# A change to a kernel

A Trainium2 kernel in raw Bass. Each change is traced through the code before it is run; then its result is given, and at the end why.

## The inputs

From the reference program:

~~~python
kernel_name = 'mk_early_fusion_d1_tok_img1024_r4_c27348'
~~~

The reference program's inputs, by name, type and shape:

~~~text
x: float32 [4, 512, 256, 4]
txt: float32 [4, 77, 256]
L0_tok_weight: float32 [256, 4]
L0_tok_weighted_sum: float32 [256, 256]
L0_attn_gate_w1: float32 [256, 64]
L0_attn_gate_b1: float32 [64]
L0_attn_gate_w2: float32 [64, 32]
L0_attn_gate_b2: float32 [32]
L0_attn_U_w: float32 [256, 32]
L0_attn_V_w: float32 [256, 32]
L0_attn_conv_w: float32 [256, 3]
L0_attn_out_w: float32 [32, 256]
L0_attn_out_b: float32 [256]
L0_ffn_rhs: float32 [256, 256]
~~~

## The kernel

This version passes the check below. Parts that the changes do not touch are left out, as marked.

~~~python
from contextlib import ExitStack
import concourse.bass as bass
from concourse import mybir
P = 128
F32 = mybir.dt.float32
F32R = mybir.dt.float32r
BF16 = mybir.dt.bfloat16
I16 = mybir.dt.int16
ALU = mybir.AluOpType
ACT = mybir.ActivationFunctionType
AX_X = mybir.AxisListType.X
LN_EPS = 1e-5
INT8_MAX = 127.0
SCALE_FLOOR = 1e-12
ROUND = 12582912.0
STEP = 16
GROUP_AT = dict(
    stats=(2, 7, 14, 25, 32, 43, 53, 60),
    rstd=(0, 4, 9, 16, 23, 32, 40, 47),
    norm=(4, 13, 23, 36, 45, 60, 71, 79),
    turn=(193, 322, 433, 593, 674, 817, 1009, 1017),
    move=(6, 16, 26, 38, 50, 62, 76, 82),
    hidden=(225, 369, 465, 625, 753, 849, 1012, 1021),
    relu=(11, 20, 34, 41, 57, 65, 81, 84),
    sums=(9, 16, 26, 34, 48, 52, 62, 67),
    gates=(-1, 371, -1, 641, -1, 881, -1, 1023),
    sigmoid=(-1, 21, -1, 44, -1, 67, -1, 86),
    gated=(-1, 10, -1, 24, -1, 39, -1, 54),
    high=(24, 25, 46, 48, 69, 70, 89, 90),
    low=(19, 20, 36, 38, 54, 57, 69, 72),
    mid=(8, 19, 27, 40, 58, 63, 78, 83),
    tap0=(10, 15, 23, 33, 45, 50),
    tap2=(11, 18, 27, 35, 49, 51),
    chip_high0=(-1, 1, 5),
    chip_high1=(-1, 2, 7),
    chip_low0=(-1, 1, 5),
    chip_low1=(-1, 3, 8),
    cast=(-1, -1, -1, 1, 3, 8, 15, 22),
    negate0=(-1, -1, -1, 10, 17, 29, 43, 59),
    add0=(-1, -1, -1, 5, 7, 14, 27, 33),
    negate1=(-1, -1, -1, 14, 22, 35, 49, 61),
    add1=(-1, -1, -1, 6, 11, 17, 28, 35),
)
ITEM_AT = dict(
    put=(-1, -1, 33, -1, -1, 56, -1, -1, 75, -1, -1, 93),
    conv=(449, 451, 561, 689, 690, 755, 929, 1015, 1019, 1024, 1028, 1031),
    mix=(450, 452, 577, 691, 694, 756, 930, 1016, 1020, 1025, 1029, 1034),
    stats=(21, 22, 29, 39, 40, 46, 56, 64, 65, 71, 76, 79),
    rstd=(12, 13, 26, 36, 37, 38, 46, 56, 58, 60, 67, 68),
    centre=(28, 31, 37, 51, 53, 64, 72, 85, 87, 94, 98, 101),
    keep=(30, 32, 39, 52, 54, 66, 74, 91, 92, 96, 100, 102),
    scale=(28, 30, 31, 41, 44, 58, 59, 68, 70, 74, 78, 81),
    round=(18, 21, 25, 31, 44, 45, 50, 55, 61, 62, 66, 70),
    lscale=(19, 20, 29, 42, 43, 48, 53, 57, 59, 65, 69, 71),
    turn=(626, 673, 693, 754, 1010, 1014, 1022, 1026, 1032, 1037, 1041, 1045),
    ints=(42, 47, 55, 73, 77, 80, 88, 95, 97, 99, 103, 104),
    product=(657, 692, 757, 1011, 1013, 1018, 1027, 1030, 1035, 1039, 1043, 1046),
    out=(37, 42, 47, 61, 63, 66, 73, 75, 77, 80, 82, 83),
    fin=(30, 34, 41, 49, 51, 52, 63, 64),
)
TXT_AT = dict(turn=289, hidden=321, gates=337, stats=4, uv=13, norm=9, move=12, relu=15,
              sigmoid=18, rstd=2)
RHS_AT = dict(turn=370, low=0, round=12, out=17, fold=24, fold_low=55, high=0, fold_high=68)
DIAG_AT = 3
WARM_AT = {1033: 1, 1036: 1, 1038: 1, 1040: 2, 1042: 2, 1044: 2, 1047: 5, 1048: 7, 1049: 2, 1050: 1, 1051:
           1, 1052: 1}
FIN_ON_DVE = 8
PLAIN = 1
BY_DMA = 3
RING = 3
X_SLOTS = 3
WARM_FIRST = 4
def early_fusion_kernel(nc, x0, x, ws, wt, txt, par, rhs, out, B, HI, T, D, ND, GH, R):
    CB = D // P
    KC = CB * ND
    L = HI + T
    PAIR = 2 * P
    HALVES = HI // PAIR
    GROUPS = B * HALVES
    ITEMS_PER_B = HALVES + 1
    ITEMS = B * ITEMS_PER_B
    TB = B * T
    assert HALVES == 2 and CB == 2 and KC == 8 and ND == 4 and GH + 2 * R == P
    C_WCAT = 0
    C_CONV = C_WCAT + CB * P
    C_OUTB = C_CONV + CB * 3
    C_B1 = C_OUTB + CB
    C_B2 = C_B1 + 1
    C_W2 = C_B2 + 1
    C_OUTW = C_W2 + P
    PAR = C_OUTW + D
    def item(j):
        b, i = divmod(j, ITEMS_PER_B)
        return b, i, (2 if i < HALVES else 1), (P if i < HALVES else T)
    LAST = ITEMS - ITEMS_PER_B
    TAPS_ON_PE = GROUPS - HALVES
    PLACES = max(max(places) for table in (GROUP_AT, ITEM_AT) for places in table.values()) + 1
    def groups(place, stage):
        return [g for g, at in enumerate(GROUP_AT[stage]) if at == place]
    def items(place, stage):
        return [j for j, at in enumerate(ITEM_AT[stage]) if at == place]
    RANGES = [(0, PAIR - 1), (PAIR - 1, L)]
    GLOB_RANGES = [(0, PAIR), (PAIR, L)]
    with ExitStack() as ctx:
        def sb(name, shape, dt=F32):
            return ctx.enter_context(nc.sbuf_tensor(name, shape, dt))
        def sem(name):
            return ctx.enter_context(nc.semaphore(name))
# ... lines 109 to 126 left out
        mv1 = sb("mv1", [P, GROUPS * 2 + B, 3])
        rstd1 = sb("rstd1", [P, GROUPS * 2 + B, 1])
        coef1 = sb("coef1", [P, GROUPS * 2 + B, 2])
        xn = sb("xn", [P, 2, 2, D])
        xnT = sb("xnT", [P, CB, B, L + 2])
# ... lines 132 to 144 left out
        outw3 = sb("outw3", [3 * R, D], F32R)
        stats2 = sb("stats2", [P, ITEMS, 2, 9])
        mv2 = sb("mv2", [P, ITEMS, 2, 2])
        rstd2 = sb("rstd2", [P, ITEMS, 2])
        amax = sb("amax", [P, ITEMS, 2])
        lscale = sb("lscale", [P, ITEMS, 2])
        qmul = sb("qmul", [P, ITEMS, 2])
        xc = sb("xc", [P, 4, 2, D + 1])
        v = sb("v", [P, 2, 2, D], I16)
        qT = sb("qT", [P, 2, CB, PAIR], BF16)
        tmp = sb("tmp", [P, 2, 2, D])
        fin = sb("fin", [P, 4, 2, D])
        rmax = sb("rmax", [P, CB])
        rscale = sb("rscale", [P, CB])
        rinv = sb("rinv", [P, CB])
        qrhs = sb("qrhs", [P, CB, D], BF16)
        rs_row = sb("rs_row", [P, D])
        srhs_high = sb("srhs_high", [P, CB, D], F32R)
        srhs_low = sb("srhs_low", [P, CB, D], F32R)
        qT_wide = sb("qT_wide", [P, 2, CB, PAIR], F32R)
        xn_txt = tmp[0:T, :, :, :].rearrange("p n t d -> p (n t) d")
        vr = fin[:, 0, :, :]
        def bank(name):
            return ctx.enter_context(nc.psum_tensor(name, [P, 512], F32))
        h_ps = [bank(f"h_ps{n}") for n in range(4)]
        xt_ps = bank("xt_ps")
        uvg_ps = bank("uvg_ps")
        qt_ps = bank("qt_ps")
        acc_ps = bank("acc_ps")
        def h_of(g):
            return h_ps[g % 4][:, :].rearrange("p (t c) -> p t c", t=2)
        def h_item(j):
            b, i, _, _ = item(j)
            if i == HALVES and b == B - 2:
                return h_of(HALVES * b)
            if i == HALVES and b == B - 1:
                return h_of(HALVES * b - 1)
            return h_of(HALVES * b + min(i, HALVES - 1))
        def wait_fin(eng, j):
            if j < FIN_ON_DVE:
                eng.wait_ge(fin_pool, j + 1)
            else:
                eng.wait_ge(fin_dve, j - FIN_ON_DVE + 1)
        x_flat = x_sb[:, :, :, :].rearrange("p s k t -> p (s k t)")
        h2 = x_flat[:, X_SLOTS * KC * PAIR - 4 * 2 * D:].rearrange("p (n t d) -> p n t d", n=4, t=2)
        SRHS = X_SLOTS * KC * PAIR - 4 * 2 * D - CB * D
        srhs = x_flat[:, SRHS:SRHS + CB * D].rearrange("p (c d) -> p c d", c=CB)
        xt_v = xt_ps[:, :].rearrange("p (c t) -> p c t", c=CB)
        qt_v = qt_ps[:, :].rearrange("p (c t) -> p c t", c=CB)
        q16_v = qt_ps[:, 0:D].bitcast(BF16).rearrange("p (c t) -> p c t", c=CB)
        v16 = v[:, :, :, :].bitcast(BF16)
        acc_v = acc_ps[:, :].rearrange("p (t c) -> p t c", t=2)
        wcat = par_sb[:, C_WCAT:C_CONV].rearrange("p (c m) -> p c m", c=CB)
        conv_in = par_sb[:, C_CONV:C_OUTB].rearrange("p (c k) -> p c k", c=CB)
        conv = conv_minus
        outb = par_sb[:, C_OUTB:C_B1]
        b1 = par_sb[0:GH, C_B1:C_B1 + 1]
        b2 = par_sb[0:HALVES * R, C_B2:C_B2 + 1]
        w2 = par_sb[:, C_W2:C_OUTW]
        outw = par_sb[0:R, C_OUTW:PAR]
        HID, URO, VRO = slice(0, GH), slice(GH, GH + R), slice(GH + R, P)
        LOADS = [(0, 1, 2, 4, 6, KC), (0, KC // 2, KC)] + [(0, KC // 2, KC)] * (GROUPS - 2)
        x_loaded = [[sem(f"x_loaded{g}_{n}") for n in range(len(LOADS[g]) - 1)] for g in range(BY_DMA)]
        ws_loaded = [sem(f"ws_loaded{c}") for c in range(CB)]
        wt_loaded = sem("wt_loaded")
        wt_spread = sem("wt_spread")
        warm_done = sem("warm_done")
        txt_loaded = sem("txt_loaded")
        par_loaded = sem("par_loaded")
        rhs_loaded = sem("rhs_loaded")
        out_stored = [sem(f"out_stored{n}") for n in range(4)]
        ident_zero = sem("ident_zero")
        ident_ready = sem("ident_ready")
# ... lines 218 to 259 left out
        xnT_ready = sem("xnT_ready")
        uvg_done = sem("uvg_done")
        hid_ready = sem("hid_ready")
        us_ready = sem("us_ready")
        us_txt_ready = sem("us_txt_ready")
        gate_done = sem("gate_done")
        gate_ready = sem("gate_ready")
# ... lines 267 to 282 left out
        qT_ready = sem("qT_ready")
        acc_done = sem("acc_done")
        acc_read = sem("acc_read")
        h2_ready = sem("h2_ready")
        fin_pool = sem("fin_pool")
        fin_dve = sem("fin_dve")
        def load_x(eng, g, n):
            k = slice(LOADS[g][n], LOADS[g][n + 1])
            src = x[g - 1, :, k, :] if g else x0[k, :, :].rearrange("k p t -> p k t")
            eng.dma_start(x_sb[:, g % X_SLOTS, k, :], src).then_inc(x_loaded[g][n], 16)
        HALF_KC = [slice(0, KC // 2), slice(KC // 2, KC)]
        def turn_of(g):
            return 16 * ((g - BY_DMA) // RING + 1)
# ... lines 296 to 298 left out
        def _(sp):
# ... lines 300 to 308 left out
            for j in range(ITEMS):
# ... lines 310 to 312 left out
                dst = out[b, i * PAIR:i * PAIR + nt * rows, :].rearrange("(t p) c -> p t c", t=nt)
                sp.dma_start(dst, src).then_inc(out_stored[j % 4], 16)
            for n in range(4):
                sp.wait_ge(out_stored[n], 16 * (ITEMS // 4))
        @block.gpsimd
        def _(pool):
            steps = [0]
            def then_wait(ins):
                steps[0] += 1
                ins.then_inc(pool_step, 1)
                pool.wait_ge(pool_step, steps[0])
# ... lines 324 to 328 left out
            def rsqrt(out_ap, var_ap, done):
                nc.gpsimd.tensor_tensor(out_ap, var_ap, exponent[0:out_ap.shape[0], 0:out_ap.shape[1]],
                                        ALU.pow).then_inc(done, 1)
            def coefficients(rows, first, n, done):
                rows, which = slice(0, rows), slice(first, first + n)
                nc.gpsimd.tensor_tensor(coef1[rows, which, :], mv1[rows, which, 0:3:2],
                                        rstd1[rows, which, :].broadcast_to([rows.stop, n, 2]),
                                        ALU.mult).then_inc(done, 1)
            def gated(g):
                b = g // HALVES
                if b >= 2:
                    pool.wait_ge(glob_high, 2 * HALVES * (b - 1))
                    pool.wait_ge(glob_low, HALVES * (b - 1))
                pool.wait_ge(gate_ready, b + 1)
                pool.wait_ge(us_ready, HALVES * (b + 1))
                nc.gpsimd.tensor_tensor(glob[:, b % 2, 0:PAIR], gate[:, b % 2, :], us[:, b % 2, :],
                                        ALU.mult).then_inc(glob_ready, 1)
# ... lines 346 to 351 left out
            def load_high(g):
                if g == BY_DMA:
                    pool.wait_ge(x_loaded[BY_DMA - 1][-1], 16)
                if g >= PLAIN + RING:
                    pool.wait_ge(tok_done, g - RING + 1)
                for n, k in enumerate(HALF_KC):
                    nc.gpsimd.dma_start(x_high[:, g % RING, k, :], x[g - 1, :, k, :]).then_inc(high_loaded[g % RING][n],
                                                                                            16)
            def add_x(g, n):
                pool.wait_ge(negated[n], g - BY_DMA + 1)
                nc.gpsimd.dma_start(x_low[:, g % RING, HALF_KC[n], :], x[g - 1, :, HALF_KC[n], :],
                                    accum_op=ALU.add).then_inc(low_ready[g % RING][n], 16)
            for place in range(PLACES):
                for g in groups(place, "cast"):
                    load_high(g)
                for g in groups(place, "add0"):
                    add_x(g, 0)
                for g in groups(place, "add1"):
# ... lines 370 to 376 left out
                for g in groups(place, "rstd"):
# ... lines 378 to 402 left out
                for g in groups(place, "gated"):
                    gated(g)
                for j in items(place, "fin"):
                    if j < FIN_ON_DVE:
                        _, _, nt, rows = item(j)
                        pool.wait_ge(acc_read, j + 1)
                        pool.wait_ge(h2_ready, j + 1)
                        if j >= 4:
                            pool.wait_ge(out_stored[j % 4], 16 * (j // 4))
# ... lines 412 to 414 left out
        def _(act):
# ... lines 416 to 421 left out
            def tap_diags():
                act.wait_ge(par_loaded, 16)
                nc.scalar.activation(conv_minus[:, :, :], conv_in, ACT.Copy, scale=-1.0).then_inc(conv_minus_ready, 1)
                act.wait_ge(conv_minus_ready, 1)
                act.wait_ge(ident_ready, 1)
                nc.scalar.activation(ident16[:, :], ident[:, :], ACT.Copy).then_inc(ident16_ready, 1)
                for c in range(CB):
                    for n, tap in enumerate((0, 2)):
                        last = nc.scalar.activation(tap_diag[:, c, n, :], ident[:, :], ACT.Copy,
                                                    scale=conv[:, c, tap:tap + 1])
                last.then_inc(diag_ready, 1)
            def split_high():
                for k in HALF_KC:
                    act.wait_ge(w_tok_ready, k.stop)
                    nc.scalar.activation(w_high[:, k, :], w_tok[:, k, :], ACT.Copy).then_inc(w_high_ready, 1)
            def chip_high(g, n):
                act.wait_ge(x_loaded[g][n], 16)
                if g - RING >= PLAIN:
                    act.wait_ge(tok_done, g - RING + 1)
                nc.scalar.activation(x_high[:, g % RING, HALF_KC[n], :], x_sb[:, g % X_SLOTS, HALF_KC[n], :],
                                     ACT.Copy).then_inc(chip_high_ready[n], 1)
            def rhs_fold_high():
                act.wait_ge(srhs_ready, 1)
                nc.scalar.activation(srhs_high[:, :, :], srhs[:, :, :], ACT.Copy).then_inc(srhs_rounded, 1)
            def negate(g, n):
                act.wait_ge(high_loaded[g % RING][n], turn_of(g))
                if g >= PLAIN + RING:
                    act.wait_ge(tok_done, g - RING + 1)
                nc.scalar.activation(x_low[:, g % RING, HALF_KC[n], :], x_high[:, g % RING, HALF_KC[n], :], ACT.Copy,
                                     scale=-1.0).then_inc(negated[n], 1)
            def txt_norm():
                act.wait_ge(txt_coef, 1)
                for b in range(B):
                    n = 2 * GROUPS + b
                    last = nc.scalar.activation(xn_txt[:, b, :], txt_sb[:, b, :], ACT.Identity,
                                                scale=coef1[0:T, n, 1:2], bias=coef1[0:T, n, 0:1])
                last.then_inc(txt_normed, 1)
            def txt_move():
                act.wait_ge(txt_turned, 1)
                for c, ps in enumerate((acc_ps, qt_ps)):
                    nc.scalar.activation(xnT[:, c, :, 1 + HI:1 + L],
                                         ps[:, 0:TB].rearrange("p (b t) -> p b t", b=B),
                                         ACT.Copy).then_inc(txt_xnT, 1)
            def txt_relu():
                act.wait_ge(txt_uvg, 1)
                act.wait_ge(par_loaded, 16)
                nc.scalar.activation(hid_txt[:, :], uvg_ps[HID, 0:TB], ACT.Relu, scale=-1.0, bias=b1).then_inc(txt_hid, 1)
            def outw_split():
                act.wait_ge(par_loaded, 16)
                for n in (0, 1):
                    nc.scalar.activation(outw3[n * R:(n + 1) * R, :], outw, ACT.Copy).then_inc(outw_high, 1)
            def txt_sigmoid():
                act.wait_ge(txt_gate_ps, 1)
                nc.scalar.activation(gate_txt[R:2 * R, :], uvg_ps[0:R, 0:TB], ACT.Sigmoid,
                                     bias=b2[0:R, :]).then_inc(txt_gate, 1)
            def put_txt(b):
                j = ITEMS_PER_B * b + HALVES
                act.wait_ge(h2_ready, j if b < B - 2 else j - 1 if b < B - 1 else LAST - 1)
                nc.scalar.activation(h_item(j)[0:T, 0, :], txt_sb[:, b, :], ACT.Copy).then_inc(txt_put, 1)
            def conv_mid(g):
                b, half = divmod(g, HALVES)
                lo, hi = RANGES[half]
                if b >= 2 and half == 0:
                    act.wait_ge(mix_done, ITEMS_PER_B * (b - 1))
                act.wait_ge(xnT_ready, g + 1)
                if half == HALVES - 1:
                    act.wait_ge(txt_xnT, 2)
                for c in range(CB):
                    nc.scalar.activation(convT[:, b % 2, c, lo:hi], xnT[:, c, b, 1 + lo:1 + hi], ACT.Identity,
                                         scale=conv[:, c, 1:2], bias=outb[:, c:c + 1]).then_inc(conv_start, 1)
            for place in range(PLACES):
                for g in groups(place, "move"):
                    b, half = divmod(g, HALVES)
                    act.wait_ge(xt_done, g + 1)
                    nc.scalar.activation(xnT[:, :, b, 1 + half * PAIR:1 + (half + 1) * PAIR], xt_v,
                                         ACT.Copy).then_inc(xnT_ready, 1)
                for g in groups(place, "relu"):
                    act.wait_ge(uvg_done, g + 1)
                    b, half = divmod(g, HALVES)
                    if b >= 2:
                        act.wait_ge(gate_done, b - 1)
                    nc.scalar.activation(hid[half * GH:(half + 1) * GH, b % 2, :], uvg_ps[HID, 0:PAIR], ACT.Relu,
                                         scale=-1.0, bias=b1).then_inc(hid_ready, 1)
                for g in groups(place, "sigmoid"):
                    b = g // HALVES
                    act.wait_ge(gate_done, b + 1)
                    if b >= 2:
                        act.wait_ge(glob_ready, 2 * (b - 1))
                    nc.scalar.activation(gate[:, b % 2, :], xt_ps[0:HALVES * R, 0:PAIR], ACT.Sigmoid,
                                         bias=b2).then_inc(gate_ready, 1)
                for g in groups(place, "high"):
                    b, half = divmod(g, HALVES)
                    lo, hi = GLOB_RANGES[half]
                    act.wait_ge(glob_ready, 2 * b + half + 1)
                    if b >= 2:
                        act.wait_ge(mix_done, ITEMS_PER_B * (b - 1))
                    for n in (half, 2):
                        nc.scalar.activation(glob3[n * R:(n + 1) * R, b % 2, lo:hi],
                                             glob[half * R:(half + 1) * R, b % 2, 0:hi - lo],
                                             ACT.Copy).then_inc(glob_high, 1)
                for j in items(place, "ints"):
                    _, _, nt, rows = item(j)
                    act.wait_ge(qt_done, j + 1)
                    if j >= 2:
                        act.wait_ge(acc_done, j - 1)
                    dst = qT if j < FIN_ON_DVE else qT_wide
                    nc.scalar.activation(dst[:, j % 2, :, 0:nt * rows], q16_v[:, :, 0:nt * rows].bitcast(I16),
                                         ACT.Copy).then_inc(qT_ready, 1)
                for g in groups(place, "norm"):
                    act.wait_ge(coef1_ready, g + 1)
                    if g >= 2:
                        act.wait_ge(xt_done, g - 1)
                    for t in range(2):
                        last = nc.scalar.activation(xn[:, g % 2, t, :], h_of(g)[:, t, :], ACT.Identity,
                                                    scale=coef1[:, 2 * g + t, 1:2], bias=coef1[:, 2 * g + t, 0:1])
                    last.then_inc(xn_ready, 1)
                for j in items(place, "centre"):
                    _, _, nt, rows = item(j)
                    act.wait_ge(var2_ready, j + 1)
                    if j >= 4:
                        act.wait_ge(v_ready, j - 3)
                    for t in range(nt):
                        last = nc.scalar.activation(xc[0:rows, j % 4, t, 0:D], h_item(j)[0:rows, t, :],
                                                    ACT.Identity, scale=-1.0, bias=mv2[0:rows, j, t, 0:1])
                    last.then_inc(xc_ready, 1)
                for j in items(place, "keep"):
                    _, _, nt, rows = item(j)
                    act.wait_ge(var2_ready, j + 1)
                    if j >= 4:
                        wait_fin(act, j - 4)
                    nc.scalar.activation(h2[0:rows, j % 4, 0:nt, :], h_item(j)[0:rows, 0:nt, :],
                                         ACT.Copy).then_inc(h2_ready, 1)
                if place == TXT_AT["norm"]:
                    txt_norm()
                if place == TXT_AT["move"]:
                    txt_move()
                if place == TXT_AT["relu"]:
                    txt_relu()
                if place == TXT_AT["sigmoid"]:
                    txt_sigmoid()
                    outw_split()
                for j in items(place, "put"):
                    put_txt(j // ITEMS_PER_B)
                for g in groups(place, "mid"):
                    conv_mid(g)
                if place == RHS_AT["high"]:
                    split_high()
                if place == RHS_AT["fold_high"]:
                    rhs_fold_high()
                for g in groups(place, "chip_high0"):
                    chip_high(g, 0)
                for g in groups(place, "chip_high1"):
                    chip_high(g, 1)
                for g in groups(place, "negate0"):
                    negate(g, 0)
                for g in groups(place, "negate1"):
                    negate(g, 1)
                if place == DIAG_AT:
                    tap_diags()
        @block.vector
        def _(dve):
            steps = [0]
            def then_wait(ins):
                steps[0] += 1
                ins.then_inc(dve_step, 1)
                dve.wait_ge(dve_step, steps[0])
# ... lines 588 to 599 left out
            for kc in range(KC):
# ... lines 601 to 605 left out
                nc.vector.tensor_tensor(w_tok[:, kc, :], ws_sb[:, c, :], wt_ps[d], ALU.mult).then_inc(w_tok_ready, 1)
            def statistics(stats, mv, src, nt, rows, done):
                for t in range(nt):
                    last = nc.vector.bn_stats(stats[0:rows, t, 0:6], src(t))
                then_wait(last)
                for t in range(nt):
                    last = nc.vector.bn_aggr(mv[0:rows, t, 0:2], stats[0:rows, t, :])
                last.then_inc(done, 1)
            TX = 2 * GROUPS
            def txt_stats():
                dve.wait_ge(txt_loaded, 16)
                statistics(stats1[:, TX:TX + B, :], mv1[:, TX:TX + B, :], lambda b: txt_sb[:, b, :], B, T, txt_var)
            def split_low():
                for n, k in enumerate(HALF_KC):
                    dve.wait_ge(w_high_ready, n + 1)
                    nc.vector.tensor_tensor(w_low[:, k, :], w_tok[:, k, :], w_high[:, k, :].bitcast(F32),
                                            ALU.subtract).then_inc(w_low_ready, 1)
            def chip_low(g, n):
                dve.wait_ge(chip_high_ready[n], g - PLAIN + 1)
                nc.vector.tensor_tensor(x_low[:, g % RING, HALF_KC[n], :], x_sb[:, g % X_SLOTS, HALF_KC[n], :],
                                        x_high[:, g % RING, HALF_KC[n], :].bitcast(F32),
                                        ALU.subtract).then_inc(chip_low_ready[n], 1)
            def rhs_round():
                dve.wait_ge(rhs_loaded, 16)
                then_wait(nc.vector.tensor_reduce(rmax[:, :], rhs_sb[:, :, :], AX_X, ALU.max,
                                                  apply_absolute_value=True))
                then_wait(nc.vector.tensor_scalar(rscale[:, :], rmax[:, :], SCALE_FLOOR, 1.0 / INT8_MAX,
                                                  ALU.max, ALU.mult))
                then_wait(nc.vector.reciprocal(rinv[:, :], rscale[:, :]))
                for c in range(CB):
                    last = nc.vector.tensor_scalar(vr[:, c, :], rhs_sb[:, c, :], rinv[:, c:c + 1], ROUND, ALU.mult,
                                                   ALU.add)
                last.then_inc(rhs_rounded, 1)
            def outw_low():
                dve.wait_ge(outw_high, 2)
                nc.vector.tensor_tensor(outw3[2 * R:3 * R, :], outw, outw3[0:R, :].bitcast(F32), ALU.subtract)
            def txt_uv_out():
                dve.wait_ge(txt_uvg, 1)
                nc.vector.tensor_copy(u_txt[VRO, :], uvg_ps[URO, 0:TB])
                for b in range(B):
                    at = slice(b * T, (b + 1) * T)
                    last = nc.vector.tensor_tensor_scan(sum_txt[VRO, at], ones[VRO, 0:T], uvg_ps[VRO, at], 0.0,
                                                        ALU.mult, ALU.add)
                last.then_inc(txt_uv, 1)
            def rhs_out():
                dve.wait_ge(rhs_turned, 1)
                nc.vector.tensor_scalar(qrhs[:, :, :], qt_v, -ROUND, None, ALU.add)
                nc.vector.tensor_scalar(rs_row[:, :], acc_ps[:, 0:D], -1.0 / INT8_MAX, None,
                                        ALU.mult).then_inc(rhs_ready, 1)
            def rhs_fold():
                dve.wait_ge(rhs_ready, 1)
                for c in range(CB):
                    last = nc.vector.tensor_tensor(srhs[:, c, :], qrhs[:, c, :], rs_row[:, :], ALU.mult)
                last.then_inc(srhs_ready, 1)
            def rhs_fold_low():
                dve.wait_ge(srhs_rounded, 1)
                nc.vector.tensor_tensor(srhs_low[:, :, :], srhs[:, :, :], srhs_high[:, :, :].bitcast(F32),
                                        ALU.subtract).then_inc(srhs_split, 1)
            def scan(b, start, n, vsrc):
                first = csum[VRO, b % 2, start - 1:start] if start else 0.0
                then_wait(nc.vector.tensor_tensor_scan(csum[VRO, b % 2, start:start + n], ones[VRO, 0:n], vsrc,
                                                       first, ALU.mult, ALU.add))
            def conv_tap(g, tap):
                b, half = divmod(g, HALVES)
                lo, hi = RANGES[half]
                for c in range(CB):
                    if tap == 0:
                        dve.wait_ge(conv_start, CB * g + c + 1)
                    else:
                        dve.wait_ge(conv_tap0, CB * g + c + 1)
                    nc.vector.scalar_tensor_tensor(
                        out=convT[:, b % 2, c, lo:hi], in0=xnT[:, c, b, lo + tap:hi + tap],
                        scalar=conv[:, c, tap:tap + 1], in1=convT[:, b % 2, c, lo:hi],
                        op0=ALU.mult, op1=ALU.add).then_inc(conv_tap0 if tap == 0 else conv_ready, 1)
            for place in range(PLACES):
                for g in groups(place, "stats"):
                    dve.wait_ge(tok_done, g + 1)
                    statistics(stats1[:, 2 * g:2 * g + 2, :], mv1[:, 2 * g:2 * g + 2, :],
                               lambda t: h_of(g)[:, t, :], 2, P, var1_ready)
                for j in items(place, "stats"):
                    _, _, nt, rows = item(j)
                    dve.wait_ge(mix_done, j + 1)
                    statistics(stats2[:, j, :, :], mv2[:, j, :, :], lambda t: h_item(j)[0:rows, t, :], nt, rows,
                               var2_ready)
                for g in groups(place, "low"):
                    b, half = divmod(g, HALVES)
                    lo, hi = GLOB_RANGES[half]
# ... lines 693 to 696 left out
                    nc.vector.tensor_tensor(glob3[other, b % 2, lo:hi], glob[own, b % 2, 0:hi - lo],
                                            glob3[own, b % 2, lo:hi].bitcast(F32), ALU.subtract).then_inc(glob_low, 1)
                for j in items(place, "scale"):
                    _, _, nt, rows = item(j)
                    a, qm = (z[0:rows, j, 0:nt] for z in (amax, qmul))
# ... lines 702 to 706 left out
                    nc.vector.reciprocal(qm, a).then_inc(qmul_ready, 1)
                for g in groups(place, "sums"):
                    b, half = divmod(g, HALVES)
                    dve.wait_ge(uvg_done, g + 1)
                    scan(b, half * PAIR, PAIR, uvg_ps[VRO, 0:PAIR])
                    if b >= 2:
                        dve.wait_ge(glob_ready, 2 * (b - 2) + half + 1)
                    nc.vector.tensor_tensor(us[half * R:(half + 1) * R, b % 2, :], uvg_ps[URO, 0:PAIR],
                                            csum[VRO, b % 2, half * PAIR:(half + 1) * PAIR],
                                            ALU.mult).then_inc(us_ready, 1)
                    if half == HALVES - 1:
                        nc.vector.scalar_tensor_tensor(out=us_txt[R:2 * R, b % 2, :], in0=sum_txt[VRO, b * T:(b + 1) * T],
                                                       scalar=csum[VRO, b % 2, HI - 1:HI],
                                                       in1=u_txt[VRO, b * T:(b + 1) * T], op0=ALU.add,
                                                       op1=ALU.mult).then_inc(us_txt_ready, 1)
                for j in items(place, "out"):
                    _, _, nt, rows = item(j)
                    dve.wait_ge(lscale_ready, j + 1)
                    dve.wait_ge(acc_done, j + 1)
                    if j >= FIN_ON_DVE:
                        dve.wait_ge(h2_ready, j + 1)
                        dve.wait_ge(out_stored[j % 4], 16 * (j // 4))
                        for t in range(nt):
                            last = nc.vector.scalar_tensor_tensor(out=fin[0:rows, j % 4, t, :],
                                                                  in0=acc_v[0:rows, t, :],
                                                                  scalar=lscale[0:rows, j, t:t + 1],
                                                                  in1=h2[0:rows, j % 4, t, :], op0=ALU.mult,
                                                                  op1=ALU.add)
                        last.then_inc(fin_dve, 1)
                        continue
                    if j >= 2:
                        wait_fin(dve, j - 2)
                    for t in range(nt):
                        last = nc.vector.scalar_tensor_tensor(out=tmp[0:rows, j % 2, t, :],
                                                              in0=acc_v[0:rows, t, :],
                                                              scalar=lscale[0:rows, j, t:t + 1],
                                                              in1=rs_row[0:rows, :], op0=ALU.mult, op1=ALU.mult)
                    last.then_inc(acc_read, 1)
                for g in groups(place, "tap0"):
                    if g < TAPS_ON_PE:
                        conv_tap(g, 0)
                for g in groups(place, "tap2"):
                    if g < TAPS_ON_PE:
                        conv_tap(g, 2)
                if place == TXT_AT["stats"]:
                    txt_stats()
                if place == TXT_AT["uv"]:
                    txt_uv_out()
                for g in groups(place, "chip_low0"):
                    chip_low(g, 0)
                for g in groups(place, "chip_low1"):
                    chip_low(g, 1)
                if place == RHS_AT["low"]:
                    split_low()
                if place == RHS_AT["round"]:
                    rhs_round()
                if place == RHS_AT["out"]:
                    rhs_out()
                if place == RHS_AT["fold"]:
                    rhs_fold()
                if place == RHS_AT["fold_low"]:
                    rhs_fold_low()
        @block.tensor
        def _(pe):
            def tok(g, kc):
                if g < PLAIN and kc in LOADS[g]:
                    pe.wait_ge(x_loaded[g][LOADS[g].index(kc)], 16)
                if g == 0:
                    pe.wait_ge(w_tok_ready, kc + 1)
                if g >= 4 and kc == 0:
                    b, half = divmod(g - 4, HALVES)
                    pe.wait_ge(h2_ready, ITEMS_PER_B * b + (half + 1 if half < HALVES - 1 else half + 2))
                if g < PLAIN:
                    for t in range(2):
                        last = nc.tensor.matmul(h_of(g)[:, t, :], x_sb[:, g % X_SLOTS, kc, t * P:(t + 1) * P], w_tok[:, kc, :],
                                                start=(kc == 0 and t == 0), stop=(kc == KC - 1),
                                                skip_group_check=True)
                else:
                    half_kc = kc // (KC // 2)
                    if kc % (KC // 2) == 0 and g < BY_DMA:
                        pe.wait_ge(chip_high_ready[half_kc], g - PLAIN + 1)
                        pe.wait_ge(chip_low_ready[half_kc], g - PLAIN + 1)
                    elif kc % (KC // 2) == 0:
                        pe.wait_ge(high_loaded[g % RING][half_kc], turn_of(g))
                        pe.wait_ge(low_ready[g % RING][half_kc], turn_of(g))
                    if g == PLAIN and kc == 0:
                        pe.wait_ge(w_high_ready, 2)
                        pe.wait_ge(w_low_ready, 2)
                    for t in range(2):
                        at = slice(t * P, (t + 1) * P)
                        nc.tensor.matmul(h_of(g)[:, t, :], x_high[:, g % RING, kc, at], w_high[:, kc, :],
                                         start=(kc == 0 and t == 0), stop=False, skip_group_check=True)
                        nc.tensor.matmul(h_of(g)[:, t, :], x_high[:, g % RING, kc, at], w_low[:, kc, :],
                                         start=False, stop=False, skip_group_check=True)
                        last = nc.tensor.matmul(h_of(g)[:, t, :], x_low[:, g % RING, kc, at], w_high[:, kc, :],
                                                start=False, stop=(kc == KC - 1), skip_group_check=True)
                if kc == KC - 1:
                    last.then_inc(tok_done, 1)
            def txt_turn():
                pe.wait_ge(ident_ready, 1)
                pe.wait_ge(txt_normed, 1)
                for c, ps in enumerate((acc_ps, qt_ps)):
                    for b in range(B):
                        last = nc.tensor.transpose(ps[:, b * T:(b + 1) * T], xn_txt[:, b, c * P:(c + 1) * P],
                                                   ident[0:T, 0:T])
                last.then_inc(txt_turned, 1)
            def txt_hidden():
                pe.wait_ge(txt_xnT, 2)
                pe.wait_ge(us_ready, 1)
                pe.wait_ge(hid_ready, 1)
                for c in range(CB):
                    last = nc.tensor.matmul(uvg_ps[:, 0:TB].rearrange("p (b t) -> p b t", b=B), wcat[:, c, :],
                                            xnT[:, c, :, 1 + HI:1 + L], start=(c == 0), stop=(c == CB - 1))
                last.then_inc(txt_uvg, 1)
            def txt_gates():
                pe.wait_ge(txt_hid, 1)
                nc.tensor.matmul(uvg_ps[0:R, 0:TB], w2[0:GH, 0:R], hid_txt[:, :], start=True, stop=True).then_inc(txt_gate_ps, 1)
            def rhs_turn():
                pe.wait_ge(rhs_rounded, 1)
# ... lines 826 to 833 left out
                last.then_inc(rhs_turned, 1)
            def turn(g):
                pe.wait_ge(xn_ready, g + 1)
                if g >= 1:
                    pe.wait_ge(xnT_ready, g)
                    pe.wait_ge(gate_ready, g // HALVES)
                for c in range(CB):
                    for t in range(2):
                        last = nc.tensor.transpose(xt_v[:, c, t * P:(t + 1) * P],
                                                   xn[:, g % 2, t, c * P:(c + 1) * P], ident[:, :])
                last.then_inc(xt_done, 1)
            def hidden(g):
                b, half = divmod(g, HALVES)
                pe.wait_ge(xnT_ready, g + 1)
                if g == 0:
                    pe.wait_ge(par_loaded, 16)
                else:
                    pe.wait_ge(us_ready, g)
                    pe.wait_ge(hid_ready, g)
                if g == 1:
                    pe.wait_ge(txt_uv, 1)
                    pe.wait_ge(txt_gate, 1)
                for c in range(CB):
                    last = nc.tensor.matmul(uvg_ps[:, 0:PAIR], wcat[:, c, :],
                                            xnT[:, c, b, 1 + half * PAIR:1 + (half + 1) * PAIR],
                                            start=(c == 0), stop=(c == CB - 1))
                last.then_inc(uvg_done, 1)
            def gates(g):
                b = g // HALVES
                pe.wait_ge(hid_ready, HALVES * (b + 1))
                nc.tensor.matmul(xt_ps[:, 0:PAIR], w2, hid[:, b % 2, :], start=True,
                                 stop=True).then_inc(gate_done, 1)
            def local(j):
                b, i, nt, rows = item(j)
                taps_here = HALVES * b >= TAPS_ON_PE
                if taps_here:
                    pe.wait_ge(conv_start, CB * GROUPS)
                    pe.wait_ge(diag_ready, 1)
                else:
                    pe.wait_ge(conv_ready, CB * HALVES * (b + 1))
                if i == HALVES:
                    pe.wait_ge(txt_put, b + 1)
                for t in range(nt):
                    at = i * PAIR + t * P
                    for c in range(CB):
                        part = h_item(j)[0:rows, t, c * P:(c + 1) * P]
                        nc.tensor.matmul(part, convT[:, b % 2, c, at:at + rows], ident[:, :], start=False, stop=False,
                                         is_transpose=True, skip_group_check=True)
                        if taps_here:
                            for n, tap in enumerate((0, 2)):
                                nc.tensor.matmul(part, xnT[:, c, b, at + tap:at + tap + rows], tap_diag[:, c, n, :],
                                                 start=False, stop=False, skip_group_check=True)
            def mix(j):
                b, i, nt, rows = item(j)
                pe.wait_ge(glob_high, 2 * (HALVES * b + min(i + 1, HALVES)))
                pe.wait_ge(glob_low, HALVES * b + min(i + 1, HALVES))
                for t in range(nt):
                    at = i * PAIR + t * P
                    last = nc.tensor.matmul(h_item(j)[0:rows, t, :], glob3[:, b % 2, at:at + rows], outw3[:, :],
                                            start=False, stop=True, skip_group_check=True)
                last.then_inc(mix_done, 1)
            def q_turn(j):
                _, _, nt, rows = item(j)
                pe.wait_ge(v_ready, j + 1)
                if j == 0:
                    pe.wait_ge(rhs_ready, 1)
                    pe.wait_ge(ident16_ready, 1)
                else:
                    pe.wait_ge(qT_ready, j)
                for c in range(CB):
                    for t in range(nt):
                        last = nc.tensor.transpose(q16_v[:, c, t * P:t * P + rows],
                                                   v16[0:rows, j % 2, t, c * P:(c + 1) * P],
                                                   ident16[0:rows, 0:rows])
                last.then_inc(qt_done, 1)
            def ffn(j):
                _, _, nt, rows = item(j)
                pe.wait_ge(qT_ready, j + 1)
                if j > FIN_ON_DVE:
                    pe.wait_ge(fin_dve, j - FIN_ON_DVE)
                elif j >= 1:
                    pe.wait_ge(acc_read, j)
                for t in range(nt):
                    at = slice(t * P, t * P + rows)
                    for c in range(CB):
                        if j < FIN_ON_DVE:
                            last = nc.tensor.matmul(acc_v[0:rows, t, :], qT[:, j % 2, c, at], qrhs[:, c, :],
                                                    start=(t == 0 and c == 0), stop=(c == CB - 1), skip_group_check=True)
                        else:
                            pe.wait_ge(srhs_split, 1)
                            for n, part in enumerate((srhs_high, srhs_low)):
                                last = nc.tensor.matmul(acc_v[0:rows, t, :], qT_wide[:, j % 2, c, at], part[:, c, :],
                                                        start=(t == 0 and c == 0 and n == 0),
                                                        stop=(c == CB - 1 and n == 1), skip_group_check=True)
                last.then_inc(acc_done, 1)
            def keep_warm(out_ap, n):
                for _ in range(n):
                    nc.tensor.matmul(out_ap, ones[:, 0:P], ones[:, 0:P], start=True, stop=True)
            pe.wait_ge(ones_ready, 1)
            keep_warm(acc_ps[:, 0:P], WARM_FIRST)
            pe.wait_ge(ident_ready, 1)
            pe.wait_ge(wt_loaded, 16)
            for d in range(ND):
                for c in range(CB):
                    n = d * CB + c
                    last = nc.tensor.transpose(wt_ps[d][:, c * P:(c + 1) * P],
                                               wt_sb[:, n:n + 1].broadcast_to([P, P]), ident[:, :])
                last.then_inc(wt_spread, 1)
            for place in range(PLACES):
                step, after = divmod(place, STEP)
                if after == 0 and step < KC * GROUPS:
                    tok(*divmod(step, KC))
                if place in WARM_AT:
                    pe.wait_ge(xnT_ready, GROUPS)
                    keep_warm(xt_ps[:, 0:P], WARM_AT[place])
                if place == TXT_AT["turn"]:
                    txt_turn()
                if place == TXT_AT["hidden"]:
                    txt_hidden()
                if place == TXT_AT["gates"]:
                    txt_gates()
                if place == RHS_AT["turn"]:
                    rhs_turn()
                for g in groups(place, "turn"):
                    turn(g)
                for g in groups(place, "hidden"):
                    hidden(g)
                for g in groups(place, "gates"):
                    gates(g)
                for j in items(place, "product"):
                    ffn(j)
                for j in items(place, "turn"):
                    q_turn(j)
                for j in items(place, "conv"):
                    local(j)
                for j in items(place, "mix"):
                    mix(j)
def kernel(x, txt, L0_tok_weight, L0_tok_weighted_sum, L0_attn_gate_w1, L0_attn_gate_b1, L0_attn_gate_w2,
           L0_attn_gate_b2, L0_attn_U_w, L0_attn_V_w, L0_attn_conv_w, L0_attn_out_w, L0_attn_out_b, L0_ffn_rhs):
# ... lines 973 to 977 left out
    B, HI, I, ND = x.shape
    T, D = txt.shape[1:]
    GH, R = L0_attn_gate_w2.shape
    G, CB = B * HI // 256, I // P
    xl = f(x.reshape(G, 256, CB, P, ND).transpose(0, 3, 2, 4, 1).reshape(G, P, CB * ND, 256))
    def by_block(a):
        return f(a.reshape(a.shape[0] // P, P, -1).transpose(1, 0, 2))
    wcat = np.concatenate([f(L0_attn_gate_w1), f(L0_attn_U_w), f(L0_attn_V_w)], axis=1)
    cols = [by_block(wcat).reshape(P, -1), by_block(f(L0_attn_conv_w)).reshape(P, -1),
# ... lines 987 to 990 left out
    for a in (f(L0_attn_gate_b1)[:, None], np.tile(f(L0_attn_gate_b2), 2)[:, None], gate_w2, f(L0_attn_out_w)):
        rows = np.zeros((P, a.shape[1]), a.dtype)
# ... lines 993 to 1004 left out
    args = [nc.dram_tensor(f"{n}_dram", a.shape, mybir.dt.from_np(a.dtype), kind="ExternalInput").ap()
            for n, a in arrays.items()]
    out = nc.dram_tensor("out_dram", (B, HI + T, D), F32, kind="ExternalOutput").ap()
# ... lines 1008 to 1011 left out
~~~

## The check

Each version is built for the chip and then run in the instruction-level simulator with its race detector on. The run must end, and the outputs must be finite and agree with the reference within bounds. A version can fail by a data race, a semaphore race, a deadlock, NaN or inf, wrong values, a read of memory that it has not written, or a refusal by the build. The simulator fills memory that was never written with NaN and refuses most reads of bytes that still belong to an earlier tile. The race detector takes semaphore waits and drains, with what follows from them, as order. Queue order serves between TensorE's matmuls and transposes, except in the row-tile case below; on another engine it does not order a compute instruction's write after an earlier compute instruction's read, whatever the distance. It also counts as data races, when nothing orders them, two engines on one PSUM bank and 32-partition quadrant, reads included; two matmuls from different row tiles of one tiling mode into one bank and quadrant; and two Pool instructions in which different Q7 cores both read or both write the same 16 partitions, the cores being counted from each operand's start partition. A wait on an engine's compute instruction covers its earlier compute instructions. Most reads of SBUF or PSUM bytes last written under another tensor's name are refused, padding included.

## Change 1, to the kernel above

~~~diff
--- before.py
+++ after.py
@@ -65,6 +65,8 @@
 WARM_AT = {1033: 1, 1036: 1, 1038: 1, 1040: 2, 1042: 2, 1044: 2, 1047: 5, 1048: 7, 1049: 2, 1050: 1, 1051:
            1, 1052: 1}
 FIN_ON_DVE = 8
+TURN_TWO = 6
+ACC_TWO = 7
 PLAIN = 1
 BY_DMA = 3
 RING = 3
@@ -180,6 +182,10 @@
             if i == HALVES and b == B - 1:
                 return h_of(HALVES * b - 1)
             return h_of(HALVES * b + min(i, HALVES - 1))
+        def q16_of(j):
+            return q16_v[(j - TURN_TWO + 1) % 2 if j >= TURN_TWO else 0]
+        def acc_of(j):
+            return acc_v[(j - ACC_TWO + 1) % 2 if j >= ACC_TWO else 0]
         def wait_fin(eng, j):
             if j < FIN_ON_DVE:
                 eng.wait_ge(fin_pool, j + 1)
@@ -191,9 +197,9 @@
         srhs = x_flat[:, SRHS:SRHS + CB * D].rearrange("p (c d) -> p c d", c=CB)
         xt_v = xt_ps[:, :].rearrange("p (c t) -> p c t", c=CB)
         qt_v = qt_ps[:, :].rearrange("p (c t) -> p c t", c=CB)
-        q16_v = qt_ps[:, 0:D].bitcast(BF16).rearrange("p (c t) -> p c t", c=CB)
+        q16_v = [ps[:, 0:D].bitcast(BF16).rearrange("p (c t) -> p c t", c=CB) for ps in (qt_ps, xt_ps)]
         v16 = v[:, :, :, :].bitcast(BF16)
-        acc_v = acc_ps[:, :].rearrange("p (t c) -> p t c", t=2)
+        acc_v = [ps[:, :].rearrange("p (t c) -> p t c", t=2) for ps in (acc_ps, uvg_ps)]
         wcat = par_sb[:, C_WCAT:C_CONV].rearrange("p (c m) -> p c m", c=CB)
         conv_in = par_sb[:, C_CONV:C_OUTB].rearrange("p (c k) -> p c k", c=CB)
         conv = conv_minus
@@ -525,7 +531,7 @@
                     if j >= 2:
                         act.wait_ge(acc_done, j - 1)
                     dst = qT if j < FIN_ON_DVE else qT_wide
-                    nc.scalar.activation(dst[:, j % 2, :, 0:nt * rows], q16_v[:, :, 0:nt * rows].bitcast(I16),
+                    nc.scalar.activation(dst[:, j % 2, :, 0:nt * rows], q16_of(j)[:, :, 0:nt * rows].bitcast(I16),
                                          ACT.Copy).then_inc(qT_ready, 1)
                 for g in groups(place, "norm"):
                     act.wait_ge(coef1_ready, g + 1)
@@ -728,7 +734,7 @@
                         dve.wait_ge(out_stored[j % 4], 16 * (j // 4))
                         for t in range(nt):
                             last = nc.vector.scalar_tensor_tensor(out=fin[0:rows, j % 4, t, :],
-                                                                  in0=acc_v[0:rows, t, :],
+                                                                  in0=acc_of(j)[0:rows, t, :],
                                                                   scalar=lscale[0:rows, j, t:t + 1],
                                                                   in1=h2[0:rows, j % 4, t, :], op0=ALU.mult,
                                                                   op1=ALU.add)
@@ -738,7 +744,7 @@
                         wait_fin(dve, j - 2)
                     for t in range(nt):
                         last = nc.vector.scalar_tensor_tensor(out=tmp[0:rows, j % 2, t, :],
-                                                              in0=acc_v[0:rows, t, :],
+                                                              in0=acc_of(j)[0:rows, t, :],
                                                               scalar=lscale[0:rows, j, t:t + 1],
                                                               in1=rs_row[0:rows, :], op0=ALU.mult, op1=ALU.mult)
                     last.then_inc(acc_read, 1)
@@ -898,31 +904,38 @@
                 if j == 0:
                     pe.wait_ge(rhs_ready, 1)
                     pe.wait_ge(ident16_ready, 1)
+                elif j == TURN_TWO:
+                    pe.wait_ge(gate_ready, B)
                 else:
-                    pe.wait_ge(qT_ready, j)
+                    pe.wait_ge(qT_ready, j - 1 if j > TURN_TWO else j)
                 for c in range(CB):
                     for t in range(nt):
-                        last = nc.tensor.transpose(q16_v[:, c, t * P:t * P + rows],
+                        last = nc.tensor.transpose(q16_of(j)[:, c, t * P:t * P + rows],
                                                    v16[0:rows, j % 2, t, c * P:(c + 1) * P],
                                                    ident16[0:rows, 0:rows])
                 last.then_inc(qt_done, 1)
             def ffn(j):
                 _, _, nt, rows = item(j)
                 pe.wait_ge(qT_ready, j + 1)
-                if j > FIN_ON_DVE:
-                    pe.wait_ge(fin_dve, j - FIN_ON_DVE)
+                if j == ACC_TWO:
+                    pe.wait_ge(us_ready, GROUPS)
+                    pe.wait_ge(hid_ready, GROUPS)
                 elif j >= 1:
-                    pe.wait_ge(acc_read, j)
+                    read = j - 1 if j > ACC_TWO else j
+                    if read > FIN_ON_DVE:
+                        pe.wait_ge(fin_dve, read - FIN_ON_DVE)
+                    else:
+                        pe.wait_ge(acc_read, read)
                 for t in range(nt):
                     at = slice(t * P, t * P + rows)
                     for c in range(CB):
                         if j < FIN_ON_DVE:
-                            last = nc.tensor.matmul(acc_v[0:rows, t, :], qT[:, j % 2, c, at], qrhs[:, c, :],
+                            last = nc.tensor.matmul(acc_of(j)[0:rows, t, :], qT[:, j % 2, c, at], qrhs[:, c, :],
                                                     start=(t == 0 and c == 0), stop=(c == CB - 1), skip_group_check=True)
                         else:
                             pe.wait_ge(srhs_split, 1)
                             for n, part in enumerate((srhs_high, srhs_low)):
-                                last = nc.tensor.matmul(acc_v[0:rows, t, :], qT_wide[:, j % 2, c, at], part[:, c, :],
+                                last = nc.tensor.matmul(acc_of(j)[0:rows, t, :], qT_wide[:, j % 2, c, at], part[:, c, :],
                                                         start=(t == 0 and c == 0 and n == 0),
                                                         stop=(c == CB - 1 and n == 1), skip_group_check=True)
                 last.then_inc(acc_done, 1)
@@ -944,8 +957,8 @@
                 if after == 0 and step < KC * GROUPS:
                     tok(*divmod(step, KC))
                 if place in WARM_AT:
-                    pe.wait_ge(xnT_ready, GROUPS)
-                    keep_warm(xt_ps[:, 0:P], WARM_AT[place])
+                    pe.wait_ge(h2_ready, ITEMS - ITEMS_PER_B)
+                    keep_warm(h_ps[0][:, 0:P], WARM_AT[place])
                 if place == TXT_AT["turn"]:
                     txt_turn()
                 if place == TXT_AT["hidden"]:
~~~

### Trace

**Step 1. The hunks.**
- Constants: `TURN_TWO = 6` and `ACC_TWO = 7` are added; no place table is altered.
- Helpers: `q16_of(j)` and `acc_of(j)` pick one of two PSUM views per item.
- Views: `q16_v` becomes a list over `qt_ps`, `xt_ps`; `acc_v` a list over `acc_ps`, `uvg_ps`.
- ScalarE "ints": reads `q16_of(j)`.
- VectorE "out", both arms: reads `acc_of(j)`.
- `q_turn`: at j = 6 waits `gate_ready >= B`; past 6 waits `qT_ready >= j - 1`; writes `q16_of(j)`.
- `ffn`: at j = 7 waits `us_ready` and `hid_ready >= GROUPS`; past 7 waits for the readers of item j - 2; writes `acc_of(j)`.
- Warm-up: waits `h2_ready >= ITEMS - ITEMS_PER_B` and writes `h_ps[0]` instead of `xt_ps`.

**Step 2. Sizes.** The `GROUP_AT` rows for `stats` and others hold 8 entries and `HALVES == 2`, so GROUPS = 8 and B = 4. ITEMS_PER_B = 3, so ITEMS = 12, which matches the 12 entries of `ITEM_AT`. CB = 2 gives D = 256.

**Step 3. Which bank each item takes.** `q16_of`: j = 0..5 use index 0 (`qt_ps`); j = 6 gives (6-6+1)%2 = 1 (`xt_ps`); 7 gives 0; 8 gives 1; 9 gives 0; 10 gives 1; 11 gives 0. `acc_of`: j = 0..6 use `acc_ps`; 7 gives 1 (`uvg_ps`); 8 gives 0; 9 gives 1; 10 gives 0; 11 gives 1. Writer and reader call the same helper, so they agree. The views are indexed as before after the helper call: `[:, c, t * P:t * P + rows]` and `[0:rows, t, :]`. A view of 256 fp32 columns bitcast to BF16 is 512 elements, split as 2 × 256. Shapes hold and both engines may access PSUM.

**Step 4. Who else uses `xt_ps` late?** `turn(g)` writes it at places 193 ... 1009, 1017; "move" reads it; `gates(g)` writes it with `nc.tensor.matmul(xt_ps[:, 0:PAIR], w2, hid[:, b % 2, :], ...)`; "sigmoid" reads it. The `gates` row is `(-1, 371, -1, 641, -1, 881, -1, 1023)`, so the last gate matmul, g = 7, stands at place 1023.

**Step 5. Where is the first write of `xt_ps` by `q_turn`?** The items' `turn` row is `(626, 673, 693, 754, 1010, 1014, 1022, 1026, ...)`. Index 6 is 1022. The PE loop `for place in range(PLACES)` therefore emits `q_turn(6)` at place 1022, one place ahead of `gates(7)` at 1023. Question: can the new wait in `q_turn(6)` be met from what is already issued?

**Step 6. Counting `gate_ready`.** The new lines are `elif j == TURN_TWO:` / `pe.wait_ge(gate_ready, B)`, that is, a wait for 4. The printed increment is in "sigmoid": `nc.scalar.activation(gate[:, b % 2, :], xt_ps[0:HALVES * R, 0:PAIR], ACT.Sigmoid, bias=b2).then_inc(gate_ready, 1)`. The sigmoid row has four real entries, at g = 1, 3, 5, 7 (places 21, 44, 67, 86), so the semaphore reaches 4 only after g = 7's sigmoid. That count agrees with its other users: `pool.wait_ge(gate_ready, b + 1)` asks for at most 4, and `turn(7)` asks for 7 // 2 = 3.

The sigmoid for g = 7 has b = 3 and first executes `act.wait_ge(gate_done, b + 1)`, a wait for 4. `gate_done` rises by 1 in each `gates(g)`: place 371 gives 1, 641 gives 2, 881 gives 3, 1023 gives 4.

**Step 7. Closing the loop.** At place 1022 PE stands on `gate_ready >= 4`. The value is at most 3, since only three gate matmuls were issued. ScalarE's fourth sigmoid stands on `gate_done >= 4`, whose fourth increment belongs to a matmul behind the waiting PE instruction in PE's own stream. The Trainium skill's page on TensorE (Matmul & The Clock Gate) says that only LDWEIGHTS may be pulled ahead and that matmuls stay in program order. Nothing lets `gates(7)` pass a wait in front of it. The two waits hold each other for ever, whatever the timing.

**Step 8. Does the order inside a place, or an earlier tok, alter this?** No: 1022 and 1023 are distinct places, and the order of `turn` before `gates` inside one place does not apply. The last `tok` step is 63 at place 63 × 16 = 1008. `turn(7)` is at 1017 and `hidden(7)` at 1021, both before 1022. Only `gates(7)` is stranded. The old code waited `qT_ready >= 6` for j = 6, and ints for j = 5 at ScalarE place 77 precedes the last sigmoid at 86, so that version had no such dependency.

**Step 9. Can PE reach place 1022 at all, with no fault before?** For j = 1..5 `q_turn` waits `qT_ready >= j`, as before. `ffn(j)` for j = 1..6 has `read = j`, not above 8, so it waits `acc_read >= j`, as before. `acc_of` and `q16_of` give the old banks over this range: products 0 to 5 stand at 657 ... 1018, and product 6 at 1027 is past the block. Warm-up places start at 1033. So nothing that executes ahead of the block is altered; no new race or wrong read precedes it.

**Step 10. `ffn` at 7.** Place 1030 is after `hidden(7)` at 1021. `us_ready >= 8` and `hid_ready >= 8` cover the VectorE and ScalarE readers of `uvg_ps`. The waits `us_ready` and `hid_ready` depend on `hidden(7)`, which is issued earlier, so this handoff has the right order. For j = 8, read = 7 waits `acc_read >= 7`, covering item 6, the last reader of `acc_ps`. For j = 9, read = 8 waits `acc_read >= 8`, covering item 7 in `uvg_ps`. For j = 10, read = 9 waits `fin_dve >= 1`, covering item 8. For j = 11, read = 10 waits `fin_dve >= 2`, covering item 9. These close.

**Step 11. Later `q_turn`.** j = 7 waits `qT_ready >= 6`, covering item 5 in `qt_ps`; j = 8 waits 7, covering item 6 in `xt_ps`. The v slot j % 2 is still gated by `v_ready >= j + 1`; its overwrite rests on Pool lines left out. That place is never reached, and the verdict does not need it.

**Step 12. Warm-up.** `h2_ready >= 9` covers keeps 0 to 8. `h_ps[0]` is used by groups 0 and 4 and by items mapped there: item 11 maps through `h_of(HALVES * 3 - 1)` = group 5, bank 1; item 8 through `h_of(4)`, bank 0. "Keep" of item 8 follows its centre (place 87 before 92) on ScalarE, and the stats of item 8 precede both. The bank is free by then, though this too lies past the block.

**Step 13. Weighing.** The forecast rests on a single certain fault: `q_turn(6)` at place 1022 waits for a sigmoid that needs `gates(7)` at place 1023 of the same TensorE stream. It holds on every schedule, and nothing earlier differs from the passing version. The run should stop with TensorE on `gate_ready` and ScalarE on `gate_done`, the other engines queued behind them.

Verdict before the run: it deadlocks (chance of passing: 2 in 100).

### Result

The version deadlocked.

~~~text
DeadlockException: Deadlock detected!
simulate(): machine quiescent with 25 timeline(s) still parked — deadlock:
  core 0 I-1734: parked on SemWait { wait: SyncWait { sync_type: semaphore, id: 184, ant_name: Some("gate_ready"), wait_mode: sem_ge_imm, wait_value: Some(4), wait_reg: None }, receive_overhead_ns: 29 }
  core 0 I-275: parked on SemWait { wait: SyncWait { sync_type: semaphore, id: 184, ant_name: Some("gate_ready"), wait_mode: sem_ge_imm, wait_value: Some(4), wait_reg: None }, receive_overhead_ns: 8 }
  core 0 I-594: parked on SemWait { wait: SyncWait { sync_type: semaphore, id: 183, ant_name: Some("gate_done"), wait_mode: sem_ge_imm, wait_value: Some(4), wait_reg: None }, receive_overhead_ns: 4 }
  core 0 I-77: parked on SemWait { wait: SyncWait { sync_type: semaphore, id: 205, ant_name: Some("fin_pool"), wait_mode: sem_ge_imm, wait_value: Some(7), wait_reg: None }, receive_overhead_ns: 0 }
  core 0 I-984: parked on SemWait { wait: SyncWait { sync_type: semaphore, id: 186, ant_name: Some("glob_high"), wait_mode: sem_ge_imm, wait_value: Some(13), wait_reg: None }, receive_overhead_ns: 7 }
[cut]
~~~

## Trying a fix

Step 7 already holds this fault: I-1734, likely TensorE, is its `gate_ready` 4 wait, and I-594 its `gate_done` 4 wait. I-275 likely is `gated(7)`; `fin_pool` 7 and `glob_high` 13 likely follow. The list is cut. `gates(7)` must precede `q_turn(6)`.

~~~diff
--- before.py
+++ after.py
@@ -24,5 +24,5 @@
     relu=(11, 20, 34, 41, 57, 65, 81, 84),
     sums=(9, 16, 26, 34, 48, 52, 62, 67),
-    gates=(-1, 371, -1, 641, -1, 881, -1, 1023),
+    gates=(-1, 371, -1, 641, -1, 881, -1, 1022),
     sigmoid=(-1, 21, -1, 44, -1, 67, -1, 86),
     gated=(-1, 10, -1, 24, -1, 39, -1, 54),
~~~

Inside place 1022 the loop emits `gates` before `q_turn`, and `hidden(7)` at 1021 already precedes both. ScalarE reaches the sigmoid at 86 before `ints` 6 at 88, so four counts can arrive. `mix(9)` at 1025 and the later two-bank handoffs also close by the printed places. The remaining risk is a left-out wait, such as the one guarding `v`, or a second fault behind the block. Chance of passing: 86 in 100.

The patched version passed the check.

The pass confirms that the group 7 gate matmul may precede item 6's turn, and that the left-out guards the forecast feared do not fail in this order. It was not run on a chip. The patch cures the fault and keeps both two-bank schemes and the warm-up move. It gives up only issuing item 6's turn before that matmul. `ffn(7)` at 1030 needs no like mend: `hidden(7)` stands at 1021.

## Why change 1 failed

A wait in an engine's stream must not need an increment that a later instruction of that stream leads to, even through another engine. The rule comes from the code's stream order, and the Trainium skill's TensorE page keeps matmuls in program order. Before the change the same places were safe: `q_turn(6)` used `qt_ps` and waited on `v_ready` and `qT_ready`, not on the last gate. A chip would hang too.

The trace in hindsight. Steps 5 to 7 decided it.

Step 8 is false in "ints for j = 5 at ScalarE place 77": index 5 of the `ints` row is 80, and 77 belongs to item 4. Since 80 still precedes 86, its conclusion holds. The same step's "Only `gates(7)` is stranded" is too narrow: items from `conv` 1024 and `product` 1027 on stand behind the block as well. Its "order of `turn` before `gates`" inside a place holds only for the groups' `turn(g)`: the items' `q_turn` is emitted after `gates`, and the patch rests on that.

The first run never reached the parts that steps 10 to 12 argue for: the `uvg_ps` alternation, the later turns with their `v` slots, and the warm-up into `h_ps[0]`. The patched version kept them all and passed, so in that order they hold together.

To carry over. For each new wait, trace the increments that its count needs back to the waiting engine's own stream, through other engines too, and compare their places with the place of the wait; no increment that the count needs may depend on an instruction issued later there.
